# A change to a kernel

A Trainium2 kernel in Tile for eight cores. Each change is traced through the code before it is run; then its result is given, and at the end why.

## The inputs

From the reference program:

~~~python
kernel_name = 'mk_decoder_postln_d1_seqx_r4_14c534'
~~~

The reference program's inputs, by name, type and shape, before any split over the cores:

~~~text
x: bfloat16 [4, 512, 256]
ctx_1024: bfloat16 [4, 512, 256]
L0_attn_Wq: bfloat16 [256, 128]
L0_attn_Wk: bfloat16 [256, 128]
L0_attn_Wg1: bfloat16 [256, 16]
L0_attn_Wg2: bfloat16 [16, 128]
L0_attn_Wv: bfloat16 [256, 256]
L0_attn_Wg: bfloat16 [256, 256]
L0_attn_bg: bfloat16 [256]
L0_attn_Wo: bfloat16 [256, 256]
L0_xattn_W_q: bfloat16 [256, 256]
L0_xattn_W_k: bfloat16 [256, 256]
L0_xattn_W_v: bfloat16 [256, 256]
L0_xattn_W_o: bfloat16 [256, 256]
L0_xattn_b_o: bfloat16 [256]
L0_ffn_W_r: bfloat16 [256, 256]
L0_ffn_W_k: bfloat16 [256, 256]
L0_ffn_W_v: bfloat16 [256, 256]
L0_ffn_mu_r: bfloat16 [256]
L0_ffn_mu_k: bfloat16 [256]
~~~

## The kernel

This version passes the check below.

~~~python
import numpy as np
import concourse.bass as bass
import concourse.tile as tile
from concourse import mybir
from concourse.libnrt import PhysicalAddress, get_dma_mask_from_physical, logical_to_physical_core_id
BF = mybir.dt.bfloat16
F32 = mybir.dt.float32
ACTF = mybir.ActivationFunctionType
ALU = mybir.AluOpType
AX = mybir.AxisListType
GROUPS = [list(range(8))]
def input_shard_spec():
    b = (("core_a", "core_b"), None, None)
    return {"x": b, "ctx_1024": b}
def _consts():
    p = np.arange(128)
    ident = np.eye(128)
    ones = np.ones((128, 128))
    ones128 = np.full((128, 128), 1.0 / 128.0)
    later = (p[:, None] > p[None, :]).astype(np.float64)
    ind = (p[:, None] // 8 == np.arange(16)[None, :]).astype(np.float64)
    bd = (p[:, None] // 8 == np.arange(256)[None, :] // 16).astype(np.float64)
    return np.concatenate([ident, ones, ones128, later, ind, bd], axis=1)
def _np_bf16(a):
    import ml_dtypes
    return np.ascontiguousarray(a).astype(ml_dtypes.bfloat16)
def kernel(tc: tile.TileContext, ins: dict, outs: list) -> None:
    nc = tc.nc
    out = outs[0]
    cst_d = nc.inline_tensor(_np_bf16(_consts()), name="cst_tab")
    qm = (np.arange(128)[:, None] // 16 == np.arange(8)[None, :]).astype(np.float64)
    qmask_d = nc.inline_tensor(_np_bf16(np.repeat(qm[:, :, None], 128, axis=2)), name="qmask_tab")
    core = np.zeros((8, 128, 1))
    core[1::2] = 1.0
    core_d = nc.inline_tensor(core.astype(np.float32), name="core_tab")
    from contextlib import ExitStack
    V, A, G = nc.vector, nc.scalar, nc.gpsimd
    mm = nc.tensor.matmul
    with ExitStack() as es:
        sb = es.enter_context(tc.sbuf_pool(name="sb", bufs=1))
        ps2 = es.enter_context(tc.psum_pool(name="ps2", bufs=2))
        ps = es.enter_context(tc.psum_pool(name="ps", bufs=3))
        psa = es.enter_context(tc.psum_pool(name="psa", bufs=1))
        def S(shape, dt, name):
            return sb.tile(shape, dt, name=name)
        def P2(shape, name, dt=F32):
            return ps2.tile(shape, dt, name=name, tag="big")
        def P1(shape, name, dt=F32):
            return ps.tile(shape, dt, name=name, tag="one")
        def PA(shape, name, dt=F32):
            return psa.tile(shape, dt, name=name, tag="av")
        es.enter_context(tc.manual_schedule())
        todo = []
        def at(t, fn, *a):
            todo.append((t, len(todo), fn, a))
        epsc = S([128, 1], F32, "epsc")
        eps8 = S([128, 1], F32, "eps8")
        c40 = S([128, 1], F32, "c40")
        mhalf = S([128, 1], F32, "mhalf")
        G.memset(mhalf[:], -0.5)
        zero = S([128, 128], BF, "zero")
        wg1 = S([128, 2, 128], BF, "wg1")
        wg2 = S([128, 128], BF, "wg2")
        recv = S([128, 2], BF, "recv")
        every = [S([128, 8, 256], BF, f"every{T}") for T in range(2)]
        V.memset(wg1[:], 0.0)
        V.memset(wg2[:], 0.0)
        V.memset(epsc[:], 1e-5)
        V.memset(eps8[:], 8e-5)
        V.memset(c40[:], 40.0)
        V.memset(zero[:], 0.0)
        V.memset(recv[:], 0.0)
        rows = S([1, 8, 256], BF, "rows")
        x_d, c_d = ins["x"], ins["ctx_1024"]
        cst = S([128, 784], BF, "cst")
        xo = S([128, 2, 256], BF, "xo")
        xp = S([128, 2, 256], BF, "xp")
        ctx = S([128, 4, 256], BF, "ctx")
        flag = S([128, 1], F32, "flag")
        def wload(eng, name, cols, key):
            t = S([128, 2, cols], BF, name)
            eng.dma_start(out=t[:], in_=ins[key][:, :].rearrange("(n p) c -> p n c", p=128))
            return t
        def bload(eng, name, key):
            t = S([128, 256], BF, name)
            eng.dma_start(out=t[:], in_=ins[key][None, :].to_broadcast((128, 256)))
            return t
        wv = wload(nc.scalar, "wv", 256, "L0_attn_Wv")
        nc.scalar.dma_start(out=cst[:, 0:128], in_=cst_d[:, 0:128])
        nc.scalar.dma_start(out=wg1[:, :, 0:16], in_=ins["L0_attn_Wg1"][:, :].rearrange("(n p) c -> p n c", p=128))
        nc.scalar.dma_start(out=wg2[0:16, :], in_=ins["L0_attn_Wg2"][:, :])
        nc.scalar.preload_act_table_set("natural_log_exp_and_others")
        pid = nc.sync.partition_id()
        half = pid % 2
        nc.sync.dma_start(out=xo[:], in_=x_d[0, bass.ds(half * 256, 256), :].rearrange("(n p) c -> p n c", p=128))
        nc.sync.dma_start(out=xp[:], in_=x_d[0, 0:256, :].rearrange("(n p) c -> p n c", p=128))
        wk = wload(nc.sync, "wk", 128, "L0_attn_Wk")
        wq = wload(nc.sync, "wq", 128, "L0_attn_Wq")
        nc.sync.dma_start(out=flag[:], in_=core_d[bass.ds(pid, 1), :, :].rearrange("a p c -> p (a c)"))
        wg = wload(nc.sync, "wg", 256, "L0_attn_Wg")
        bg = bload(nc.sync, "bg", "L0_attn_bg")
        nc.sync.dma_start(out=ctx[:], in_=c_d[0].rearrange("(n p) c -> p n c", p=128))
        xwk = wload(nc.sync, "xwk", 256, "L0_xattn_W_k")
        xwv = wload(nc.sync, "xwv", 256, "L0_xattn_W_v")
        wo = wload(nc.sync, "wo", 256, "L0_attn_Wo")
        xwq = wload(nc.sync, "xwq", 256, "L0_xattn_W_q")
        bo = bload(nc.sync, "bo", "L0_xattn_b_o")
        xwo = wload(nc.sync, "xwo", 256, "L0_xattn_W_o")
        fwr = wload(nc.sync, "fwr", 256, "L0_ffn_W_r")
        fwk = wload(nc.sync, "fwk", 256, "L0_ffn_W_k")
        fwv = wload(nc.sync, "fwv", 256, "L0_ffn_W_v")
        mu = S([128, 2, 2], BF, "mu")
        qmask = S([128, 8, 128], BF, "qmask")
        nc.gpsimd.dma_start(out=cst[:, 128:784], in_=cst_d[:, 128:784])
        with nc.allow_non_contiguous_dma(reason="256 two-byte values each"):
            nc.gpsimd.dma_start(out=mu[:, 0, :], in_=ins["L0_ffn_mu_r"].rearrange("(n p) -> p n", p=128))
            nc.gpsimd.dma_start(out=mu[:, 1, :], in_=ins["L0_ffn_mu_k"].rearrange("(n p) -> p n", p=128))
        nc.gpsimd.dma_start(out=qmask[:], in_=qmask_d[:, :, :])
        ident = cst[:, 0:128]
        ones = cst[:, 128:256]
        ones128 = cst[:, 256:384]
        later = cst[:, 384:512]
        ind = cst[:, 512:528]
        bdm = cst[:, 528:784]
        va = S([128, 4, 16, 17], BF, "va")
        G.memset(va[:, :, :, 16:17], 1.0)
        def transpose(dst, src):
            nc.tensor.transpose(dst, src, ident)
        psum = {}
        def tsl(T):
            return slice(T * 128, (T + 1) * 128)
        def transposes(src, j, name):
            pt = psum[name] = P1([128, 2, 256], name, BF)
            for i in range(2):
                for c in range(2):
                    transpose(pt[:, c, i * 128 : (i + 1) * 128], src[:, j + i, c * 128 : (c + 1) * 128])
        wvc = S([128, 2, 256], BF, "wvc")
        wvm = S([128, 32], F32, "wvm")
        wvr = S([128, 2, 16, 16, 8], BF, "wvr")
        def head_means():
            V.tensor_reduce(wvm[:], wv[:].rearrange("p c (h v) -> p (c h) v", v=16), AX.X, ALU.add)
            V.tensor_scalar(wvm[:], wvm[:], 1.0 / 16.0, None, ALU.mult)
        def centre(c):
            V.tensor_tensor(
                wvc[:, c, :].rearrange("p (h v) -> p h v", v=16),
                wv[:, c, :].rearrange("p (h v) -> p h v", v=16),
                wvm[:, 16 * c : 16 * c + 16].unsqueeze(2).to_broadcast((128, 16, 16)),
                ALU.subtract,
            )
        def replicate(eng, c, b):
            eng.tensor_copy(
                out=wvr[:, c, 8 * b : 8 * b + 8],
                in_=wvc[:, c, :].rearrange("p (h v) -> p v h", v=16)[:, 8 * b : 8 * b + 8, :].unsqueeze(3).to_broadcast((128, 8, 16, 8)),
            )
        wg1T = S([128, 256], BF, "wg1T")
        wgg = S([128, 2, 128], BF, "wgg")
        def g1t():
            p = psum["g1"] = P1([128, 256], "g1p", BF)
            for c in range(2):
                transpose(p[:, c * 128 : (c + 1) * 128], wg1[:, c, :])
        def g12():
            p = psum["g12"] = P1([128, 2, 128], "ggp")
            for c in range(2):
                mm(p[:, c, :], lhsT=wg1T[:, c * 128 : (c + 1) * 128], rhs=wg2[:], start=True, stop=True)
        xoT = S([128, 2, 256], BF, "xoT")
        xpT = S([128, 2, 256], BF, "xpT")
        qkT = S([128, 2, 256], BF, "qkT")
        ga = S([128, 2, 128], F32, "ga")
        lown = S([128, 2, 128], F32, "lown")
        g = S([128, 2, 128], F32, "g")
        gz = S([128, 8, 128], F32, "gz")
        def lanes(name, w_, T):
            p = psum[name, T] = P1([128, 128], name)
            for c in range(2):
                mm(p[:], lhsT=w_[:, c, :], rhs=xoT[:, c, tsl(T)], start=c == 0, stop=c == 1)
        def lcopy(name, i, T):
            A.copy(out=qkT[:, i, tsl(T)], in_=psum[name, T][:])
        def gates_a(T):
            A.activation(ga[:, T, :], psum["kg", T][:], ACTF.Abs)
        def gates_a2(T):
            A.activation(ga[:, T, :], ga[:, T, :], ACTF.Exp, scale=-1.0)
        def gates_b(T):
            A.activation(ga[:, T, :], ga[:, T, :], ACTF.Ln, bias=1.0)
        def gates_c(T):
            V.scalar_tensor_tensor(lown[:, T, :], psum["kg", T][:], 0.0, ga[:, T, :], ALU.min, ALU.subtract)
        def gates_d(T):
            A.activation(g[:, T, :], lown[:, T, :], ACTF.Exp, scale=1.0 / 16.0)
        def gates_rep():
            G.memset(gz[:, :, 0:1], 0.0)
            G.tensor_copy(out=gz[:, :, 1:128], in_=g[:, 1, 1:128].unsqueeze(1).to_broadcast((128, 8, 127)))
        vrs = S([128, 2, 2, 8, 128], BF, "vrs")
        u = S([128, 2, 2, 8, 128], BF, "u")
        st = S([128, 2, 2, 8, 128], BF, "st")
        w = S([128, 2, 2, 8, 128], BF, "w")
        def values(name, T, b, j0=0, n=8):
            vr = psum[name] = P2([128, n, 128], name)
            for j in range(n):
                for c in range(2):
                    mm(vr[:, j, :], lhsT=wvr[:, c, 8 * b + j0 + j].rearrange("p h k -> p (h k)"), rhs=xoT[:, c, tsl(T)], start=c == 0, stop=c == 1)
        def vcopy(name, T, b):
            A.copy(out=vrs[:, T, b], in_=psum[name][:])
        def umul(eng, T, b, j0=0, n=8, name=None):
            src = psum[name][:] if name else vrs[:, T, b, j0 : j0 + n]
            eng.tensor_tensor(u[:, T, b, j0 : j0 + n], src, qkT[:, 0, tsl(T)].unsqueeze(1).to_broadcast((128, n, 128)), ALU.mult)
        def wmul(eng, T, b, j0=0, n=8):
            eng.tensor_tensor(w[:, T, b, j0 : j0 + n], st[:, T, b, j0 : j0 + n], qkT[:, 1, tsl(T)].unsqueeze(1).to_broadcast((128, n, 128)), ALU.mult)
        def scan(T, b, j, n=1):
            V.tensor_tensor_scan(
                st[:, T, b, j : j + n, :].rearrange("p j f -> p (j f)"),
                g[:, T, :] if n == 1 else gz[:, 0:n, :].rearrange("p j f -> p (j f)"),
                u[:, T, b, j : j + n, :].rearrange("p j f -> p (j f)"),
                0.0,
                ALU.mult,
                ALU.add,
            )
        at(2.6, head_means)
        at(3.5, centre, 0)
        at(3.5, g1t)
        at(3.9, lambda: V.tensor_copy(out=wg1T[:], in_=psum["g1"][:]))
        at(4.0, replicate, G, 0, 0)
        at(4.1, centre, 1)
        at(4.3, g12)
        at(4.45, replicate, V, 1, 0)
        at(4.5, transposes, xo, 0, "xoTp")
        at(5.0, lambda: V.tensor_copy(out=wgg[:], in_=psum["g12"][:]))
        at(5.0, replicate, G, 0, 1)
        at(5.1, transposes, xp, 0, "xpTp")
        at(5.15, lambda: A.copy(out=xoT[:, :, 128:256], in_=psum["xoTp"][:, :, 128:256]))
        at(5.4, lambda: V.tensor_copy(out=xoT[:, :, 0:128], in_=psum["xoTp"][:, :, 0:128]))
        at(5.45, lambda: V.tensor_copy(out=xpT[:], in_=psum["xpTp"][:]))
        at(5.6, lanes, "kg", wgg, 1)
        at(5.7, lanes, "k", wk, 1)
        at(5.8, replicate, V, 1, 1)
        at(5.85, values, "vr10a", 1, 0, 0, 4)
        at(5.9, gates_a, 1)
        at(5.9, gates_a2, 1)
        at(6.4, lcopy, "k", 0, 1)
        at(6.5, gates_b, 1)
        at(6.9, gates_c, 1)
        at(7.0, umul, V, 1, 0, 0, 4, "vr10a")
        at(7.1, gates_d, 1)
        at(7.3, values, "vr10b", 1, 0, 4, 4)
        at(7.5, gates_rep)
        at(7.8, scan, 1, 0, 0)
        at(7.8, scan, 1, 0, 1)
        at(7.8, scan, 1, 0, 2)
        at(7.8, scan, 1, 0, 3)
        at(8.9, umul, V, 1, 0, 4, 4, "vr10b")
        at(9.7, scan, 1, 0, 4)
        at(9.7, scan, 1, 0, 5)
        at(9.7, scan, 1, 0, 6)
        at(9.7, scan, 1, 0, 7)
        at(8.2, values, "vr11", 1, 1)
        at(9.1, vcopy, "vr11", 1, 1)
        at(10.0, lanes, "q", wq, 1)
        at(10.6, lcopy, "q", 1, 1)
        at(10.4, umul, G, 1, 1, 4, 4)
        at(11.5, umul, G, 1, 1, 0, 4)
        at(12.8, wmul, G, 1, 0)
        at(14.9, scan, 1, 1, 0, 4)
        at(12.4, scan, 1, 1, 4, 4)
        at(16.0, wmul, V, 1, 1)
        tm = [(1, 0), (1, 1), (0, 0)]
        gt = S([128, 3, 128], F32, "gt")
        ltok = S([128, 3, 128], BF, "ltok")
        vt = S([128, 3, 256], BF, "vt")
        er = S([128, 3, 128], F32, "er")
        kt = S([128, 3, 128], BF, "kt")
        dec = S([128, 2, 128], F32, "dec")
        qd = S([128, 3, 128], BF, "qd")
        bds = S([128, 2, 256], BF, "bds")
        def tokens(name, w_, pool):
            p = psum[name] = pool([128, 3, 128], name)
            for i, (a, n) in enumerate(tm):
                for c in range(2):
                    mm(p[:, i, :], lhsT=(xoT, xpT)[a][:, c, tsl(n)], rhs=w_[:, c, :], start=c == 0, stop=c == 1)
        def tvalues(i):
            a, n = tm[i]
            p = psum["vp%d" % i] = P1([128, 256], "vp")
            for c in range(2):
                mm(p[:], lhsT=(xoT, xpT)[a][:, c, tsl(n)], rhs=wvc[:, c, :], start=c == 0, stop=c == 1)
        def tvcopy(i):
            p = psum["vp%d" % i]
            if tm[i][0]:
                A.activation(vt[:, i, :], p[:], ACTF.Copy, scale=flag[:])
            else:
                A.copy(out=vt[:, i, :], in_=p[:])
        def tgates_a():
            A.activation(gt[:], psum["kt"][:], ACTF.Abs)
        def tgates_a2():
            A.activation(gt[:], gt[:], ACTF.Exp, scale=-1.0)
        def tgates_a3():
            A.activation(gt[:], gt[:], ACTF.Ln, bias=1.0)
        def tgates_b():
            V.scalar_tensor_tensor(ltok[:], psum["kt"][:], 0.0, gt[:], ALU.min, ALU.subtract)
        def suffix():
            rp = psum["rp"] = P1([128, 3, 128], "rp")
            mm(rp[:, 0, :], lhsT=later, rhs=ltok[:, 0, :], start=True, stop=False)
            mm(rp[:, 0, :], lhsT=ones, rhs=ltok[:, 1, :], start=False, stop=True)
            mm(rp[:, 1, :], lhsT=later, rhs=ltok[:, 1, :], start=True, stop=True)
            mm(rp[:, 2, :], lhsT=later, rhs=ltok[:, 2, :], start=True, stop=True)
        def states():
            stp = psum["st"] = P1([128, 2, 256], "stp")
            mm(stp[:, 0, :], lhsT=kt[:, 0, :], rhs=vt[:, 0, :], start=True, stop=False)
            mm(stp[:, 0, :], lhsT=kt[:, 1, :], rhs=vt[:, 1, :], start=False, stop=True)
            mm(stp[:, 1, :], lhsT=kt[:, 2, :], rhs=vt[:, 2, :], start=True, stop=True)
        def decay(T):
            V.tensor_tensor_scan(dec[:, T, :], g[:, T, :], zero[:], 1.0, ALU.mult, ALU.add)
        def qdecay(T):
            G.tensor_tensor(qd[:, T, :], dec[:, T, :], qkT[:, 1, tsl(T)], ALU.mult)
        at(6.9, tokens, "kt", wgg, P1)
        at(7.6, tgates_a)
        at(7.6, tgates_a2)
        at(7.6, tgates_a3)
        at(8.85, tgates_b)
        at(9.2, suffix)
        at(9.6, tokens, "kp", wk, PA)
        at(10.2, lambda: A.activation(er[:], psum["rp"][:], ACTF.Exp, scale=1.0 / 16.0))
        for i in range(3):
            at(10.3 + i * 0.3, tvalues, i)
            at(10.8 + i * 0.4, tvcopy, i)
        at(12.0, lambda: V.tensor_tensor(kt[:], psum["kp"][:], er[:], ALU.mult))
        at(12.2, states)
        at(13.5, lambda: V.tensor_tensor(bds[:], psum["st"][:], bdm.unsqueeze(1).to_broadcast((128, 2, 256)), ALU.mult))
        at(11.3, lanes, "kg", wgg, 0)
        at(11.4, lanes, "k", wk, 0)
        at(11.5, lanes, "q", wq, 0)
        at(11.9, gates_a, 0)
        at(11.9, gates_a2, 0)
        at(12.3, gates_b, 0)
        at(12.35, lcopy, "k", 0, 0)
        at(12.36, lcopy, "q", 1, 0)
        at(12.7, gates_c, 0)
        at(12.8, gates_d, 0)
        at(14.0, decay, 1)
        at(14.1, decay, 0)
        at(14.2, qdecay, 1)
        at(14.25, qdecay, 0)
        at(15.85, lambda: A.activation(qd[:, 2, :], qd[:, 1, :], ACTF.Copy, scale=dec[:, 0, 127:128]))
        at(12.3, values, "vr00", 0, 0)
        at(15.0, vcopy, "vr00", 0, 0)
        at(13.5, values, "vr01", 0, 1)
        at(17.3, vcopy, "vr01", 0, 1)
        at(16.0, umul, G, 0, 0, 0, 4)
        at(17.95, umul, G, 0, 0, 4, 4)
        at(19.0, umul, G, 0, 1, 0, 4)
        at(20.35, umul, G, 0, 1, 4, 4)
        ez = S([128, 2, 256], F32, "ez")
        zc = S([128, 2, 256], F32, "zc")
        gate = S([128, 2, 256], F32, "gate")
        def gate_mm(T):
            zp = psum["z%d" % T] = P1([128, 256], "zp")
            for c in range(2):
                mm(zp[:], lhsT=xoT[:, c, tsl(T)], rhs=wg[:, c, :], start=c == 0, stop=False)
            mm(zp[:], lhsT=ones128, rhs=bg[:], start=False, stop=True)
        def gate_a(T):
            A.activation(zc[:, T, :], psum["z%d" % T][:], ACTF.Relu, bias=c40[:])
        def gate_a2(T):
            A.activation(ez[:, T, :], zc[:, T, :], ACTF.Exp, scale=-1.0, bias=c40[:])
        def gate_b(T):
            A.activation(ez[:, T, :], ez[:, T, :], ACTF.Ln, bias=1.0)
        def gate_b2(T):
            A.activation(ez[:, T, :], ez[:, T, :], ACTF.Exp, scale=-1.0)
        def gate_out(T):
            V.scalar_tensor_tensor(gate[:, T, :], zc[:, T, :], 40.0, ez[:, T, :], ALU.subtract, ALU.mult)
        at(12.2, gate_mm, 1)
        at(12.9, gate_a, 1)
        at(12.9, gate_a2, 1)
        at(16.15, gate_b, 1)
        at(16.15, gate_b2, 1)
        at(16.8, gate_out, 1)
        at(21.6, gate_mm, 0)
        at(22.9, gate_a, 0)
        at(22.9, gate_a2, 0)
        at(24.0, gate_b, 0)
        at(24.0, gate_b2, 0)
        at(25.8, gate_out, 0)
        x2 = S([128, 2, 256], BF, "x2")
        x2T = S([128, 2, 260], BF, "x2T")
        x1s = S([128, 2, 256], BF, "x1s")
        qbds = S([128, 2, 2, 8, 128], BF, "qbds")
        mvs, rss, st6s = {}, {}, {}
        POW = ("t0l1", "t1l2")
        def ln_stats(yp, name, n=128):
            st6 = S([n, 6], F32, name + "6")
            mvs[name] = S([n, 2], F32, name + "mv")
            st6s[name] = st6
            V.bn_stats(out=st6[:], in_=yp)
        def ln_aggr(name):
            V.bn_aggr(out=mvs[name][:], in_=st6s[name][:])
            if name in POW:
                V.tensor_scalar(mvs[name][:, 1:2], mvs[name][:, 1:2], 1e-5, None, ALU.add)
        def ln_rs(name):
            n = mvs[name].shape[0]
            rs = rss[name] = S([n, 1], F32, name + "rs")
            if name in POW:
                G.tensor_tensor(rs[:], mvs[name][:, 1:2], mhalf[0:n], ALU.pow)
                return
            A.activation(rs[:], mvs[name][:, 1:2], ACTF.Ln, bias=epsc[0:n])
        def ln_rs2(name):
            if name not in POW:
                A.activation(rss[name][:], rss[name][:], ACTF.Exp, scale=-0.5)
        def ln_out(yp, name, dst):
            V.tensor_scalar(dst, yp, mvs[name][:, 0:1], rss[name][:], ALU.subtract, ALU.mult)
        def transpose_tile(src, name):
            pt = psum[name] = P1([128, 2, 128], name, BF)
            for c in range(2):
                transpose(pt[:, c, :], src[:, c * 128 : (c + 1) * 128])
        sqs = S([128, 2, 256], F32, "sqs")
        ss = S([128, 2, 16], F32, "ss")
        ogs = S([128, 2, 256], F32, "ogs")
        ogn = S([128, 2, 256], BF, "ogn")
        ogT = S([128, 2, 2, 128], BF, "ogT")
        x1T = S([128, 2, 2, 128], BF, "x1T")
        qs = S([128, 2, 2, 128], BF, "qs")
        def o_mm(T):
            op = psum["o%d" % T] = P1([128, 256], "op")
            opv = op[:].rearrange("p (h v) -> p h v", v=16)
            mm(op[:], lhsT=qd[:, T, :], rhs=bds[:, T, :], start=True, stop=False, skip_group_check=True)
            if T == 1:
                mm(op[:], lhsT=qd[:, 2, :], rhs=bds[:, 0, :], start=False, stop=False, skip_group_check=True)
            for b in range(2):
                for j in range(8):
                    mm(opv[:, :, 8 * b + j], lhsT=w[:, T, b, j, :], rhs=ind, start=False, stop=True, skip_group_check=True)
        def o_sq(T):
            op = psum["o%d" % T]
            A.activation(sqs[:, T, :], op[:], ACTF.Square)
        def o_sum(T):
            V.tensor_reduce(ss[:, T, :], sqs[:, T, :].rearrange("p (h v) -> p h v", v=16), AX.X, ALU.add)
        def o_gate(T):
            V.tensor_tensor(ogs[:, T, :], psum["o%d" % T][:], gate[:, T, :], ALU.mult)
        def o_rs(T):
            A.activation(ss[:, T, :], ss[:, T, :], ACTF.Ln, scale=1.0 / 16.0, bias=eps8[:])
        def o_rs2(T):
            A.activation(ss[:, T, :], ss[:, T, :], ACTF.Exp, scale=-0.5)
        def o_norm(T):
            V.tensor_tensor(
                ogn[:, T, :].rearrange("p (h v) -> p h v", v=16),
                ogs[:, T, :].rearrange("p (h v) -> p h v", v=16),
                ss[:, T, :].unsqueeze(2).to_broadcast((128, 16, 16)),
                ALU.mult,
            )
        def y1_mm(T):
            yp = psum["y1%d" % T] = P1([128, 256], "y1")
            mm(yp[:], lhsT=ident, rhs=xo[:, T, :], start=True, stop=False)
            for c in range(2):
                mm(yp[:], lhsT=ogT[:, T, c, :], rhs=wo[:, c, :], start=False, stop=c == 1)
        def q_mm(T):
            qp = psum["q%d" % T] = P1([128, 2, 128], "qp")
            for d in range(2):
                for c in range(2):
                    mm(qp[:, d, :], lhsT=xwq[:, c, d * 128 : (d + 1) * 128], rhs=x1T[:, T, c, :], start=c == 0, stop=c == 1)
        def q_bd(T, d):
            V.tensor_tensor(qbds[:, T, d], qmask[:], qs[:, T, d, :].unsqueeze(1).to_broadcast((128, 8, 128)), ALU.mult)
        def evac(copy, dst, name):
            copy(out=dst, in_=psum[name][:])
        def y1_stats(T):
            ln_stats(psum["y1%d" % T][:], "t%dl1" % T)
        def y2_stats(T):
            ln_stats(psum["y2%d" % T][:], "t%dl2" % T)
        def y1_aggr(T):
            ln_aggr("t%dl1" % T)
        def y2_aggr(T):
            ln_aggr("t%dl2" % T)
        also = {o_sum: o_gate, o_rs: o_rs2, y1_stats: y1_aggr, y2_stats: y2_aggr, ln_rs: ln_rs2}
        def tail(T, copy, times):
            n = "t%d" % T
            steps = [
                (o_mm, T),
                (o_sq, T),
                (o_sum, T),
                (o_rs, T),
                (o_norm, T),
                (transpose_tile, ogn[:, T, :], n + "og"),
                (evac, copy, ogT[:, T], n + "og"),
                (y1_mm, T),
                (y1_stats, T),
                (ln_rs, n + "l1"),
                (lambda: ln_out(psum["y1%d" % T][:], n + "l1", x1s[:, T, :]),),
                (transpose_tile, x1s[:, T, :], n + "x1"),
                (evac, copy, x1T[:, T], n + "x1"),
                (q_mm, T),
                (evac, copy, qs[:, T], "q%d" % T),
                (q_bd, T, 0),
                (q_bd, T, 1),
            ]
            assert len(steps) == len(times)
            for t, (fn, *a) in zip(times, steps):
                at(t, fn, *a)
                if fn in also:
                    at(t, also[fn], *a)
        tail(1, A.copy, [16.7, 17.0, 17.3, 17.65, 18.0, 18.4, 18.7, 19.0, 19.6, 20.1, 20.4, 21.0, 21.3, 21.6, 22.0, 22.3, 22.9])
        at(17.7, scan, 0, 0, 0)
        at(18.4, scan, 0, 0, 1)
        at(18.4, scan, 0, 0, 2)
        at(18.4, scan, 0, 0, 3)
        at(18.4, scan, 0, 0, 4)
        at(20.1, scan, 0, 0, 5)
        at(20.9, scan, 0, 0, 6)
        at(20.9, scan, 0, 0, 7)
        at(21.5, scan, 0, 1, 0)
        at(21.5, scan, 0, 1, 1)
        at(21.5, wmul, G, 0, 0)
        at(23.5, scan, 0, 1, 2)
        at(23.5, scan, 0, 1, 3)
        at(23.5, scan, 0, 1, 4)
        at(23.5, scan, 0, 1, 5)
        at(23.5, scan, 0, 1, 6)
        at(23.5, scan, 0, 1, 7)
        at(25.6, wmul, V, 0, 1)
        def warm_tile():
            psum["warm"] = PA([128, 512], "warm")
        def warm():
            if "warm" not in psum:
                warm_tile()
            mm(psum["warm"][:], lhsT=ident, rhs=wvr[:, 0, 0:4].rearrange("p a h k -> p (a h k)"), start=True, stop=True, skip_group_check=True)
        for t in (17.1, 17.2, 18.45, 18.5, 19.15, 19.3, 19.35, 21.1, 21.15, 21.4, 21.9, 22.0, 22.05, 22.1):
            at(t, warm)
        ctxT = S([128, 2, 512], BF, "ctxT")
        kcT = S([128, 2, 512], BF, "kcT")
        def kc_mm(d):
            p = psum["kc%d" % d] = P1([128, 512], "kcp")
            for c in range(2):
                mm(p[:], lhsT=xwk[:, c, d * 128 : (d + 1) * 128], rhs=ctxT[:, c, :], start=c == 0, stop=c == 1)
        def vc_mm(k):
            p = psum["vc%d" % k] = P1([128, 256], "vcp")
            for c in range(2):
                mm(p[:], lhsT=ctxT[:, c, k * 128 : (k + 1) * 128], rhs=xwv[:, c, :], start=c == 0, stop=c == 1)
        def vc_copy(k):
            A.copy(out=va[:, k, :, 0:16], in_=psum["vc%d" % k][:].rearrange("p (h v) -> p h v", v=16))
        for i, j in enumerate((0, 2)):
            at(14.6 + i * 0.1, transposes, ctx, j, "ctxTp%d" % i)
            at((18.2, 18.95)[i], lambda j=j, i=i: A.copy(out=ctxT[:, :, j * 128 : (j + 2) * 128], in_=psum["ctxTp%d" % i][:]))
        for d in range(2):
            at((19.45, 20.15)[d], kc_mm, d)
            at((20.1, 20.6)[d], lambda d=d: A.copy(out=kcT[:, d, :], in_=psum["kc%d" % d][:]))
        for k in range(4):
            at((20.8, 21.7, 22.1, 22.5)[k], vc_mm, k)
            at((21.5, 22.3, 22.55, 22.8)[k], vc_copy, k)
        muf = S([128, 2, 2], F32, "muf")
        omu = S([128, 2, 2], F32, "omu")
        wmix = S([128, 2, 2, 2, 256], BF, "wmix")
        wvT = S([128, 2, 256], BF, "wvT")
        fT = S([128, 2, 2, 256], BF, "fT")
        def mu_prep():
            G.tensor_copy(out=muf[:], in_=mu[:])
            G.tensor_scalar(omu[:], muf[:], -1.0, 1.0, ALU.mult, ALU.add)
        def f_tr(i, wf):
            pt = psum["f%d" % i] = P1([128, 2, 256], "fwt", BF)
            for d in range(2):
                for c in range(2):
                    transpose(pt[:, c, d * 128 : (d + 1) * 128], wf[:, d, c * 128 : (c + 1) * 128])
        def f_scale(i, j):
            for c in range(2):
                V.tensor_scalar(wmix[:, i, j, c, :], fT[:, i, c, :], (muf, omu)[j][:, i, c : c + 1], None, ALU.mult)
        at(24.0, mu_prep)
        for i, wf in ((0, fwr), (1, fwk), (2, fwv)):
            t = (35.6, 36.4, 40.0)[i]
            at(t, f_tr, i, wf)
            at(t + 0.3, evac, V.tensor_copy, fT[:, i] if i < 2 else wvT[:], "f%d" % i)
            if i < 2:
                at(t + 0.7, f_scale, i, 0)
                at(t + 0.7, f_scale, i, 1)
        units = [(T, d, k) for T in (1, 0) for d in range(2) for k in range(4)]
        pts = {}
        def scores(n):
            T, d, k = units[n]
            scp = psum["s%d" % n] = P2([128, 8, 128], "scp")
            for hh in range(2):
                mm(scp[:, 4 * hh : 4 * hh + 4, :], lhsT=kcT[:, d, k * 128 : (k + 1) * 128], rhs=qbds[:, T, d, 4 * hh : 4 * hh + 4, :], start=True, stop=True)
        def expo(n):
            pts[n] = sb.tile([128, 8, 128], BF, name="pt", tag="pt", bufs=6)
            A.activation(pts[n][:], psum["s%d" % n][:], ACTF.Exp, scale=0.25)
        def av(n):
            T, d, k = units[n]
            if d + k == 0:
                psum["av%d" % T] = PA([128, 16, 17], "av")
            for h in range(8):
                mm(psum["av%d" % T][:, 8 * d + h, :], lhsT=pts[n][:, h, :], rhs=va[:, k, 8 * d + h, :], start=d + k + h == 0, stop=k == 3, skip_group_check=True)
        E1, E0 = 23.9, 33.0
        for n in range(16):
            t = E1 + 0.95 * n if n < 8 else E0 + 0.95 * (n - 8)
            at(t, expo, n)
            at(t - (1.2 if n < 2 else 0.9), scores, n)
            at(t + 0.95 if n < 8 else max(t + 0.95, 36.7 + 0.01 * n), av, n)
        tail(0, V.tensor_copy, [26.4, 26.65, 26.9, 27.6, 27.9, 28.3, 28.5, 28.7, 29.1, 29.6, 29.9, 30.4, 30.6, 30.9, 31.2, 31.5, 32.1])
        mbd = S([128, 2, 8, 16], BF, "mbd")
        pq = S([128, 2, 512], BF, "pq")
        nmax = S([128, 1], BF, "nmax")
        safe_f = S([1, 1], F32, "safe_f")
        safe = S([1, 1], mybir.dt.int32, "safe")
        reg = {}
        def m_mm():
            p = psum["m"] = P1([128, 2, 8, 16], "mq")
            for d in range(2):
                for c in range(2):
                    blk = xwq[:, c, d * 128 : (d + 1) * 128]
                    mm(p[:, d].rearrange("p h v -> p (h v)"), lhsT=blk, rhs=blk, start=c == 0, stop=c == 1)
        def m_mask():
            V.tensor_tensor(mbd[:], psum["m"][:], qmask[:, :, 0:16].unsqueeze(1).to_broadcast((128, 2, 8, 16)), ALU.mult)
        def kn_mm(d):
            p = psum["kn%d" % d] = P1([128, 512], "kn")
            mm(p[:], lhsT=mbd[:, d].rearrange("p h v -> p (h v)"), rhs=kcT[:, d, :], start=True, stop=True)
        def kn_mul(d):
            V.tensor_tensor(pq[:, d, :], psum["kn%d" % d][:], kcT[:, d, :], ALU.mult)
        def kn_sum():
            p = psum["n2"] = P1([128, 4, 2, 8], "n2")
            for k in range(4):
                for d in range(2):
                    mm(p[:, k, d, :], lhsT=pq[:, d, k * 128 : (k + 1) * 128], rhs=qmask[:, :, 0], start=True, stop=True)
        def kn_max():
            V.tensor_reduce(nmax[:], psum["n2"][:].rearrange("p k d h -> p (k d h)"), AX.X, ALU.max)
        def kn_t():
            p = psum["nt"] = P1([1, 128], "nt")
            mm(p[:], lhsT=nmax[:], rhs=ident, start=True, stop=True)
        def kn_cmp():
            V.tensor_reduce(safe_f[:], psum["nt"][:], AX.X, ALU.max)
        def kn_cmp2():
            V.tensor_scalar(safe[:], safe_f[:], 324.0, None, ALU.is_le)
        ENG = (mybir.EngineType.PE, mybir.EngineType.Activation, mybir.EngineType.DVE)
        def kn_load():
            reg["safe"] = nc.values_load(safe[0:1, 0:1], engines=ENG, min_val=0, max_val=1, skip_runtime_bounds_check_because="a comparison's result")
        at(27.4, m_mm)
        at(28.05, m_mask)
        at(32.0, kn_mm, 0)
        at(32.7, kn_mul, 0)
        at(32.9, kn_mm, 1)
        at(33.4, kn_mul, 1)
        at(34.0, kn_sum)
        at(34.3, kn_max)
        at(34.6, kn_t)
        at(34.8, kn_cmp)
        at(34.8, kn_cmp2)
        at(35.2, kn_load)
        negm = S([128, 128], BF, "negm")
        negmT = S([128, 128], BF, "negmT")
        mrow = S([128, 16], F32, "mrow")
        mbk = S([128, 2, 8, 128], BF, "mbk")
        def exact(T):
            pool = P1 if T else P2
            for d in range(2):
                for h in range(8):
                    p = pool([128, 512], "qk")
                    mm(p[:], lhsT=qbds[:, T, d, h, :], rhs=kcT[:, d, :], start=True, stop=True)
                    V.tensor_reduce(mrow[:, 8 * d + h : 8 * d + h + 1], p[:], AX.X, ALU.max)
            V.memset(negm[:], 0.0)
            V.tensor_scalar(negm[:, 0:16], mrow[:], -1.0, None, ALU.mult)
            p = pool([128, 128], "nm", BF)
            transpose(p[:], negm[:])
            V.tensor_copy(out=negmT[:], in_=p[:])
            for d in range(2):
                V.tensor_tensor(
                    mbk[:, d],
                    negmT[:].unsqueeze(1).to_broadcast((128, 8, 128)),
                    ident[:, 8 * d : 8 * d + 8].unsqueeze(2).to_broadcast((128, 8, 128)),
                    ALU.mult,
                )
            for d in range(2):
                for k in range(4):
                    for hh in range(2):
                        p = pool([128, 4, 128], "sx")
                        mm(p[:], lhsT=kcT[:, d, k * 128 : (k + 1) * 128], rhs=qbds[:, T, d, 4 * hh : 4 * hh + 4, :], start=True, stop=False)
                        mm(p[:], lhsT=ones, rhs=mbk[:, d, 4 * hh : 4 * hh + 4, :], start=False, stop=True)
                        pt = sb.tile([128, 4, 128], BF, name="px", tag="px", bufs=2)
                        A.activation(pt[:], p[:], ACTF.Exp, scale=0.25)
                        for h in range(4):
                            hd = 8 * d + 4 * hh + h
                            mm(psum["av%d" % T][:, hd, :], lhsT=pt[:, h, :], rhs=va[:, k, hd, :], start=d + k + hh + h == 0, stop=k == 3, skip_group_check=True)
        def guard(T):
            with tc.If(reg["safe"] == 0, preferred_fallthrough_block=False):
                exact(T)
        at(36.2, guard, 1)
        at(E0 + 0.95 * 8 + 0.25, guard, 0)
        at_ = S([128, 2, 256], BF, "at")
        atT = S([128, 2, 2, 128], BF, "atT")
        rc = S([128, 2, 16], F32, "rc")
        def a_norm(T):
            avp = psum["av%d" % T]
            V.reciprocal(rc[:, T, :], avp[:, :, 16])
            V.tensor_tensor(at_[:, T, :].rearrange("p (h v) -> p h v", v=16), avp[:, :, 0:16], rc[:, T, :].unsqueeze(2).to_broadcast((128, 16, 16)), ALU.mult)
        def y2_a(T):
            y2 = psum["y2%d" % T] = P1([128, 256], "y2")
            mm(y2[:], lhsT=ident, rhs=x1s[:, T, :], start=True, stop=False)
            mm(y2[:], lhsT=ones128, rhs=bo[:], start=False, stop=False)
        def y2_b(T):
            for c in range(2):
                mm(psum["y2%d" % T][:], lhsT=atT[:, T, c, :], rhs=xwo[:, c, :], start=False, stop=c == 1)
        def finish(T, times):
            n = "t%d" % T
            steps = [
                (a_norm, T),
                (transpose_tile, at_[:, T, :], n + "at"),
                (evac, V.tensor_copy, atT[:, T], n + "at"),
                (y2_a, T),
                (y2_b, T),
                (y2_stats, T),
                (ln_rs, n + "l2"),
                (lambda: ln_out(psum["y2%d" % T][:], n + "l2", x2[:, T, :]),),
                (transpose_tile, x2[:, T, :], n + "x2"),
                (evac, V.tensor_copy, x2T[:, :, 1 + T * 128 : 129 + T * 128], n + "x2"),
            ]
            assert len(steps) == len(times)
            for t, (fn, *a) in zip(times, steps):
                at(t, fn, *a)
                if fn in also:
                    at(t, also[fn], *a)
        finish(1, [36.3, 37.0, 37.3, 37.4, 37.7, 38.2, 38.7, 39.0, 39.6, 39.8])
        E = E0 + 0.95 * 8
        finish(0, [E + 0.5, E + 1.2, E + 1.5, E - 0.4, E + 1.7, E + 2.3, E + 3.0, E + 3.4, E + 4.0, E + 4.3])
        x3 = [S([128, 256], BF, f"x3{T}") for T in range(2)]
        x3row = S([1, 256], BF, "x3row")
        er_ = S([128, 2, 256], F32, "er_")
        kr = S([128, 2, 256], BF, "kr")
        ka = S([128, 2, 256], BF, "ka")
        y3T = S([128, 2, 256], BF, "y3T")
        G.memset(y3T[:, :, 128:129], 0.0)
        toks = (slice(0, 129), slice(129, 256))
        def f_tiles(T):
            if T:
                p = P1([128, 508], "frk")
                psum["r1"], psum["k1"] = (p[:, i * 254 : i * 254 + 254].rearrange("p (d f) -> p d f", d=2) for i in range(2))
            else:
                psum["r0"], psum["k0"] = P2([128, 2, 129], "fr")[:], P2([128, 2, 129], "fk")[:]
        def f_mm(T, w_, d):
            if w_ and d == 0:
                f_tiles(T)
            p = psum["rk"[w_] + "%d" % T]
            for i in range(2):
                for c in range(2):
                    x_ = x2T[:, c, slice(toks[T].start + 1 - i, toks[T].stop + 1 - i)]
                    mm(p[:, d, :], lhsT=wmix[:, w_, i, c, d * 128 : (d + 1) * 128], rhs=x_, start=d + i + c == 0 and w_ * T == 0, stop=i + c == 2, skip_group_check=True)
        def f_relu(T):
            A.activation(kr[:, :, toks[T]], psum["k%d" % T], ACTF.Relu)
        def f_square(T):
            V.tensor_tensor(ka[:, :, toks[T]], kr[:, :, toks[T]], kr[:, :, toks[T]], ALU.mult)
        def sig_a(T):
            A.activation(er_[:, :, toks[T]], psum["r%d" % T], ACTF.Exp, scale=-1.0)
        def sig_b(T):
            V.tensor_scalar(er_[:, :, toks[T]], er_[:, :, toks[T]], 1e18, 1.0, ALU.min, ALU.add)
        def sig_c(T):
            A.activation(er_[:, :, toks[T]], er_[:, :, toks[T]], ACTF.Ln)
        def sig_d(T):
            A.activation(er_[:, :, toks[T]], er_[:, :, toks[T]], ACTF.Exp, scale=-1.0)
        def o3_mm(T):
            n = toks[T].stop - toks[T].start
            fp = psum["fo%d" % T] = P1([128, 2, n], "fo")
            for d in range(2):
                for c in range(2):
                    mm(fp[:, d, :], lhsT=wvT[:, c, d * 128 : (d + 1) * 128], rhs=ka[:, c, toks[T]], start=d + c == 0, stop=c == 1, skip_group_check=True)
        def y3_mul(T):
            V.tensor_tensor(y3T[:, :, toks[T]], psum["fo%d" % T][:], er_[:, :, toks[T]], ALU.mult)
        LN3 = {1: (128, 1, 128), 0: (128, 0, 0), 2: (1, 1, 128)}
        def y3_a(L):
            n, T, _ = LN3[L]
            yp = psum["y3%d" % L] = P1([n, 256], "y3")
            mm(yp[:], lhsT=ident[:, 0:n], rhs=x2[:, T, :], start=True, stop=False, skip_group_check=True)
        def y3_b(L):
            n, _, t0 = LN3[L]
            for c in range(2):
                mm(psum["y3%d" % L][:, c * 128 : (c + 1) * 128], lhsT=y3T[:, c, t0 : t0 + n], rhs=ident, start=False, stop=True, skip_group_check=True)
        def y3_stats(L):
            ln_stats(psum["y3%d" % L][:], "l3%d" % L, LN3[L][0])
        def y3_out(L):
            ln_out(psum["y3%d" % L][:], "l3%d" % L, x3row[:] if L == 2 else x3[L][:])
        F1, F = 44.0, E + 4.6
        for T, t in ((1, F1), (0, F)):
            for w_ in (1, 0):
                for d in range(2):
                    at(t + 0.1, f_mm, T, w_, d)
            at(t + 0.7, f_relu, T)
            at(t + 0.8, sig_a, T)
            at(t + 1.0, f_square, T)
            at(t + 1.2, sig_b, T)
            at(t + 1.3, o3_mm, T)
            at(t + 1.6, sig_c, T)
            at(t + 1.9, sig_d, T)
            at(t + 2.1, y3_mul, T)
        for L, t in ((1, F1), (0, F), (2, F + 0.2)):
            at(t + 1.9, y3_a, L)
            at(t + 2.4, y3_b, L)
            at(t + 2.7, y3_stats, L)
            at(t + 3.05, ln_aggr, "l3%d" % L)
            at(t + 3.1, ln_rs, "l3%d" % L)
            at(t + 3.15, ln_rs2, "l3%d" % L)
            at(t + 3.6, y3_out, L)
        at(F - 0.5, lambda: V.tensor_copy(out=x2T[:, :, 0], in_=recv[:]))
        lastc = S([128, 2], BF, "lastc")
        def phys(arm, r):
            return logical_to_physical_core_id(arm.logical - arm.logical % 8 + r, arm.node_id_4)
        def send(arm, to, dst, src, sem):
            me = phys(arm, arm.logical % 8)
            pa = PhysicalAddress.from_phys(phys(arm, to), node_id=arm.node_id_4)
            cc.remote_dma(dst, src, remote_sem=sem, pid=pa.pnc, routing_id=pa.rid, dma_engine_mask=get_dma_mask_from_physical(me, phys(arm, to)))
        def incs(arm, senders, to):
            return sum(get_dma_mask_from_physical(phys(arm, r), phys(arm, to)).bit_count() for r in senders)
        ov = out[:, :, :].rearrange("b (h t p) c -> t p (b h) c", h=2, p=128)
        def exchange_last():
            G.tensor_copy(out=lastc[:], in_=x2T[:, :, 256])
            for arm in tc.SwitchCoreId([mybir.EngineType.Pool]):
                r = arm.logical % 8
                if r % 2 == 0:
                    send(arm, r + 1, recv[:], lastc[:], cc.sems[0])
                else:
                    cc.wait_inc(cc.sems[0], incs(arm, [r - 1], r), acquire=[recv[:]])
        def gather(T):
            for arm in tc.SwitchCoreId([mybir.EngineType.Pool, mybir.EngineType.SP]):
                r = arm.logical % 8
                if r:
                    send(arm, 0, every[T][:, r, :], x3[T][:], cc.sems[1 + T])
                    if T == 0:
                        send(arm, 0, rows[:, r, :], x3row[:], cc.sems[3])
                else:
                    nc.sync.dma_start(out=ov[T, :, 0, :], in_=x3[T][:])
                    if T == 0:
                        nc.sync.dma_start(out=ov[1, 0:1, 0, :], in_=x3row[:])
                    cc.wait_inc(cc.sems[1 + T], incs(arm, range(1, 8), 0), acquire=[every[T][:]])
                    nc.sync.dma_start(out=ov[T, :, 1:8, :], in_=every[T][:, 1:8, :])
                    if T == 0:
                        cc.wait_inc(cc.sems[3], incs(arm, range(1, 8), 0), acquire=[rows[:]])
                        nc.sync.dma_start(out=ov[1, 0:1, 1:8, :], in_=rows[:, 1:8, :])
        at(40.1, exchange_last)
        at(F1 + 3.9, gather, 1)
        at(F + 4.2, gather, 0)
        cc = es.enter_context(tc.collective(replica_groups=GROUPS, shared_outs=[recv[:], every[0][:], every[1][:], rows[:]], sems=4))
        for t, i, fn, a in sorted(todo, key=lambda e: e[:2]):
            fn(*a)
~~~

## The check

Each version is built for the chip and then run in the instruction-level simulator with its race detector on. The run must end, and the outputs must be finite and agree with the reference within bounds. A version can fail by a data race, a semaphore race, a deadlock, NaN or inf, wrong values, a read of memory that it has not written, or a refusal by the build. The simulator fills memory that was never written with NaN and refuses most reads of bytes that still belong to an earlier tile. Tile gives a tile its slot at its first write; tiles of one tag take their slots in the order in which the code first writes them, while other ready work may be reordered; a deadlock over slots is found when the kernel is built.

## Change 1, to the kernel above

~~~diff
--- before.py
+++ after.py
@@ -728,7 +728,7 @@
             for i in range(2):
                 for c in range(2):
                     x_ = x2T[:, c, slice(toks[T].start + 1 - i, toks[T].stop + 1 - i)]
-                    mm(p[:, d, :], lhsT=wmix[:, w_, i, c, d * 128 : (d + 1) * 128], rhs=x_, start=d + i + c == 0 and w_ * T == 0, stop=i + c == 2, skip_group_check=True)
+                    mm(p[:, d, :], lhsT=wmix[:, w_, i, c, d * 128 : (d + 1) * 128], rhs=x_, start=i + c == 0, stop=i + c == 2, skip_group_check=True)
         def f_relu(T):
             A.activation(kr[:, :, toks[T]], psum["k%d" % T], ACTF.Relu)
         def f_square(T):
@@ -746,7 +746,7 @@
             fp = psum["fo%d" % T] = P1([128, 2, n], "fo")
             for d in range(2):
                 for c in range(2):
-                    mm(fp[:, d, :], lhsT=wvT[:, c, d * 128 : (d + 1) * 128], rhs=ka[:, c, toks[T]], start=d + c == 0, stop=c == 1, skip_group_check=True)
+                    mm(fp[:, d, :], lhsT=wvT[:, c, d * 128 : (d + 1) * 128], rhs=ka[:, c, toks[T]], start=c == 0, stop=c == 1, skip_group_check=True)
         def y3_mul(T):
             V.tensor_tensor(y3T[:, :, toks[T]], psum["fo%d" % T][:], er_[:, :, toks[T]], ALU.mult)
         LN3 = {1: (128, 1, 128), 0: (128, 0, 0), 2: (1, 1, 128)}
@@ -822,5 +822,26 @@
         at(F1 + 3.9, gather, 1)
         at(F + 4.2, gather, 0)
         cc = es.enter_context(tc.collective(replica_groups=GROUPS, shared_outs=[recv[:], every[0][:], every[1][:], rows[:]], sems=4))
-        for t, i, fn, a in sorted(todo, key=lambda e: e[:2]):
+        order = [
+            0, 1, 2, 3, 4, 5, 6, 7, 8, 9, 10, 11, 12, 13, 14, 15, 16, 17, 18, 19, 20, 21, 22, 23, 47, 24, 25,
+            26, 27, 48, 49, 50, 240, 270, 28, 37, 29, 32, 168, 30, 38, 64, 31, 39, 53, 33, 79, 51, 41, 67, 34,
+            40, 52, 68, 35, 36, 55, 69, 54, 81, 42, 45, 56, 80, 57, 59, 43, 44, 58, 60, 87, 82, 61, 65, 72,
+            74, 88, 138, 62, 73, 76, 46, 89, 70, 66, 75, 139, 90, 83, 93, 63, 78, 91, 140, 141, 99, 71, 331,
+            92, 84, 94, 100, 102, 152, 154, 101, 153, 248, 103, 120, 85, 142, 121, 155, 143, 122, 144, 104,
+            123, 95, 156, 105, 86, 124, 96, 158, 128, 157, 77, 145, 106, 125, 97, 107, 129, 146, 126, 159,
+            147, 108, 131, 127, 148, 109, 130, 160, 132, 149, 110, 150, 161, 111, 133, 162, 134, 112, 151,
+            113, 163, 135, 164, 114, 136, 115, 137, 116, 165, 117, 98, 166, 227, 118, 167, 228, 173, 230, 229,
+            180, 231, 183, 119, 232, 179, 233, 169, 249, 234, 182, 174, 235, 186, 236, 170, 185, 175, 189,
+            237, 188, 250, 238, 239, 192, 251, 191, 252, 241, 195, 253, 242, 194, 198, 243, 176, 244, 201,
+            171, 245, 254, 255, 181, 197, 184, 246, 187, 190, 193, 256, 196, 177, 200, 247, 204, 257, 258,
+            259, 172, 207, 203, 178, 206, 199, 202, 210, 209, 213, 212, 216, 215, 219, 218, 222, 225, 260,
+            262, 205, 221, 208, 211, 214, 217, 220, 263, 265, 264, 224, 223, 266, 267, 226, 261, 274, 275,
+            268, 277, 276, 269, 278, 271, 279, 272, 280, 281, 273, 282, 286, 332, 283, 288, 289, 284, 287,
+            291, 285, 298, 293, 290, 300, 295, 292, 301, 296, 299, 303, 294, 302, 305, 307, 304, 310, 297,
+            306, 308, 311, 317, 309, 312, 324, 318, 325, 313, 319, 314, 326, 315, 320, 327, 321, 316, 328,
+            322, 329, 323, 333, 330, 334,
+        ]
+        assert sorted(order) == list(range(len(todo)))
+        for i in order:
+            _, _, fn, a = todo[i]
             fn(*a)
~~~

### Trace

1. The diff, hunk by hunk.
 - `f_mm`: `start` changes from `d + i + c == 0 and w_ * T == 0` to `i + c == 0`. It touches tiles `fr`, `fk` (tag "big") and the shared `frk` (tag "one").
 - `o3_mm`: `start` changes from `d + c == 0` to `c == 0`, on tile `fo` (tag "one").
 - The last loop: the time sort is replaced by a literal `order` over `todo`. Every buffer, PSUM tag and collective call is issued in a new sequence.

2. `f_mm` flags. One call runs (i,c) = (0,0), (0,1), (1,0), (1,1) on `p[:, d, :]`, so a whole group is issued in one call. Does the start at d=1 spoil d=0? The Trainium skill's PSUM page says `first_mm` clears the bits of the 2 KiB bank but not the data. The d=0 group already has all four products, and nothing adds to it later. `fr` takes 2*129*4 = 1032 bytes and `frk` 508*4 = 2032 bytes, one bank each. This closes because no two groups are open at once.

3. `o3_mm`. For each d, c=0 starts and c=1 adds before d=1 begins. The same argument closes it.

4. Numbering `todo`. 0–46 is the first state work and 47–63 the token path. 64–98 holds the T=0 lanes and gates, and 99–119 is `tail(1)`. 120–137 is the T=0 scans with both `wmul`s, 138–151 `warm`, 152–167 the context, 168–178 the mixing weights. 179+3n, 180+3n and 181+3n are `expo`, `scores`, `av`, and 227–247 is `tail(0)`. 248–261 is the norm bound and the guards, 262–273 `finish(1)`, 274–285 `finish(0)`. 286–309 is the FFN, 310–330 the last norms. 331 is the `recv` copy, 332 `exchange_last`, 333 and 334 the gathers. That makes 335 entries.

5. First stretch: `0..23, 47, 24, ...`. 240 and 270 come very early. Are `rss["t0l1"]` and `rss["t1l2"]` missing then? `if name not in POW:` skips the body for both names, so both calls emit nothing.

6. Tag "one", three slots. After 39 the live tiles are `kt`, `kg0`, `q1`. 51 ends `kt` and 40 ends `q1` before 52 (`rp`) and 55 (`vp0`) fill to three. 54 and 56 then free two for 57 and 59. At 99 the live set is `q0`, `z0`, `o1`. In the middle, 106 holds `m`, `kc1`, `og`, with `kc0` ended by 157. 169 holds `m`, `f1`, `f0`; 249 ends `m` before 234. Near the end 277 holds the T=1 `y2`, `at` and the T=0 `y2`. 324 holds `y31`, `y30`, `y32`, after 309 ended `fo0`. The count never passes three.

7. Tag "big", two slots. 37 joins `vr10b`, and 32 frees that one. 79 and 81 hold `vr00` and `vr01`, which 80 and 82 end. `scores` runs at most two ahead of `expo`; 222 and 225 hold their tiles until 221 and 224. `exact(0)` at 261 comes after both, so its `P2` tiles find slots.

8. Tags "av" and "pt". `kp` ends at 61, before 138 makes `warm`; the last `warm`, 151, precedes 181. 262 reads `av1` before 205 makes `av0`, with guard 260 before 262. For `pt`, six are live after 194, and 181 precedes 197. Later `expo` 13 (218) makes six again, and 205 precedes 221. No slot cycle appears.

9. Data order of the scans and products. 43 follows scans 28–31 and 33–36. 46 follows 44 and 45. 130 follows 120–127, and 137 follows 128, 129, 131–136. 99 follows 43, 46, 63, 76, 78. 227 follows 77, 130, 137. Each `w` and `qd` exists before its matmul.

10. FFN order: `286, 332, 283, 288, 289, 284, 287`. Here `k1` d=0, then `r1` d=0 and d=1, then `k1` d=1 share `frk`. 286 runs with `w_` = 1 and d = 0, so `f_tiles` has set the names. By step 2 each group is complete before the next start. 290 follows 287 and 291 follows 289.

11. `y3T` column 128: 311 reads the zero from `G.memset(y3T[:, :, 128:129], 0.0)` before 309 writes `toks[0]`, which ends at 129. 325 follows 309 for the row redone by L=2. 333 follows 316, and 334 follows 323 and 330. These close.

12. Entry 331: `V.tensor_copy(out=x2T[:, :, 0], in_=recv[:])`. It now stands after 71, while 332 stands after 286. Who writes `recv` before that read? Only `V.memset(recv[:], 0.0)`. The neighbour's token arrives by `send(arm, r + 1, recv[:], lastc[:], cc.sems[0])`, and the odd core waits for it in `cc.wait_inc(..., acquire=[recv[:]])`, both inside 332. In the earlier time sort 332 was at 40.1 and 331 at F - 0.5 = 44.7, after the wait. Nothing copies `recv` again later.

13. Can the early copy still see the sent data? The sender's `lastc` comes from `x2T[:, :, 256]`, which 273 writes after attention. On the receiving core, the Pool wait is traced after the copy, so the copy carries no dependence on it. The traced program asks for the memset's zeros, and column 0 stays 0 on all odd cores.

14. Effect. For T=0, i=1, `slice(0, 129)` makes column 0 the previous token of local token 0. On odd cores that token should be the even core's last one. With zero instead, the `omu` half of both mixes vanishes for that token. `kr`, `er_` and row 0 of `x3[0]` change: the first row of the second half of every sequence. The values stay finite.

15. A race as well? The odd core's copy of `recv` and the peer's remote write have no printed wait between them. `cc` is entered before the loop, so a readiness signal given there would not cover the copy. Where that signal is placed is not printed, and the Trainium skill does not say.

16. Forecast. The accumulation flags, slots and remaining order hold. The `recv` copy moved ahead of the exchange is a fault on every schedule: zero replaces the neighbour's last token on the odd cores, and finite wrong rows follow. A reported race on `recv` is possible and would be met earlier, but rests on an unprinted signal, so wrong values rank first.

Verdict before the run: it gives wrong values (chance of passing: 6 in 100).

### Result

The version failed with a data race.

~~~text
concourse.bass_interp.WorkerRaceCondition: Worker process crashed during simulation: 2 (exit code 1), 8 (exit code 1)
Worker 2 raised bass_rust.RaceCondition: Multi-core race on recv_116: prior op issued by core 1, current op issued by core 0 (detected on core 1)
WRITE(recv_116) without proper synchronization with prior op READ(recv_116) which is core 1 DVE instruction #38, but this WRITE is only synchronized with core 1 DVE instructions through #7.
Prior Instruction I-483 : DVE TensorCopy wait:S[DMAHOSTGEN0_88]>=16 out=[dt.bfloat16@x2T_206_set:[[520, 128], [260, 2]]] in=[dt.bfloat16@recv_116_set:[[2, 128], [1, 2]]]  update:S[DVE_88]++1 layer=timed_kernel
Current Instruction I-1363 :  PL RemoteDMAHostgenTriggerAnt wait:S[monotonic_255]>=R[Pool_monotonic_255_cnt] out=[dt.bfloat16@recv_116_set:[[2, 128], [1, 2]]] in=[dt.bfloat16@lastc_243_set:[[2, 128], [1, 2]]] local_sem_update=SyncUpdate(sync_type='semaphore', id=129, ant_name='DMAHOSTGEN1_88', update_mode='sem-add-imm', update_value=16, update_reg=None) dma_engine_masks=[65535] alu_ops=[0] n_srcs=[1] n_dsts=[1] dst_core_ids=[5] dst_routing_ids=[0] dst_write_sems=[101] dst_write_sem_names=['collective_0_88'] src_core_ids=[256] src_read_sems=[256] src_read_sem_names=['']  layer=timed_kernel
Prior Instruction Traceback:
File "kernel.py", line 847, in kernel
fn(*a)
File "kernel.py", line 786, in <lambda>
at(F - 0.5, lambda: V.tensor_copy(out=x2T[:, :, 0], in_=recv[:]))
Current Instruction Traceback:
File "kernel.py", line 847, in kernel
fn(*a)
File "kernel.py", line 802, in exchange_last
send(arm, r + 1, recv[:], lastc[:], cc.sems[0])
File "kernel.py", line 793, in send
E
~~~

## Trying a fix

Steps 12, 13 and 15 found it: I-483, core 1's DVE #38, is entry 331's copy of `recv_116`; I-1363 is core 0's send in entry 332. DVE #7 is likely `V.memset(recv[:], 0.0)`, the seventh. A repair must trace 331 after 332 and before 298.

~~~diff
--- before.py
+++ after.py
@@ -827,5 +827,5 @@
             26, 27, 48, 49, 50, 240, 270, 28, 37, 29, 32, 168, 30, 38, 64, 31, 39, 53, 33, 79, 51, 41, 67, 34,
             40, 52, 68, 35, 36, 55, 69, 54, 81, 42, 45, 56, 80, 57, 59, 43, 44, 58, 60, 87, 82, 61, 65, 72,
-            74, 88, 138, 62, 73, 76, 46, 89, 70, 66, 75, 139, 90, 83, 93, 63, 78, 91, 140, 141, 99, 71, 331,
+            74, 88, 138, 62, 73, 76, 46, 89, 70, 66, 75, 139, 90, 83, 93, 63, 78, 91, 140, 141, 99, 71,
             92, 84, 94, 100, 102, 152, 154, 101, 153, 248, 103, 120, 85, 142, 121, 155, 143, 122, 144, 104,
             123, 95, 156, 105, 86, 124, 96, 158, 128, 157, 77, 145, 106, 125, 97, 107, 129, 146, 126, 159,
@@ -838,5 +838,5 @@
             262, 205, 221, 208, 211, 214, 217, 220, 263, 265, 264, 224, 223, 266, 267, 226, 261, 274, 275,
             268, 277, 276, 269, 278, 271, 279, 272, 280, 281, 273, 282, 286, 332, 283, 288, 289, 284, 287,
-            291, 285, 298, 293, 290, 300, 295, 292, 301, 296, 299, 303, 294, 302, 305, 307, 304, 310, 297,
+            291, 285, 331, 298, 293, 290, 300, 295, 292, 301, 296, 299, 303, 294, 302, 305, 307, 304, 310, 297,
             306, 308, 311, 317, 309, 312, 324, 318, 325, 313, 319, 314, 326, 315, 320, 327, 321, 316, 328,
             322, 329, 323, 333, 330, 334,
~~~

On odd cores the copy now follows `cc.wait_inc` with `acquire=[recv[:]]`, so it waits for the neighbour's token, and the only reader of column 0, the T=0 `f_mm` from 298 on, follows the copy. The even cores send without waiting for a peer's data, so no cycle arises. The list still holds 335 entries once each. The remaining risk is a second fault elsewhere in the new order; a recount of tag "one" near the end stays at three tiles. Chance of passing: 88 in 100.

The patched version passed the check.

The pass confirms that entry 331's place was the fault and that the rest of the new order and the accumulation flags get through the check; the patched version was not run on a chip. The patch cures the fault and gives up only the copy's early place in the list. Any place after 332 and before 298 keeps the order that the copy needs, for instance directly after 332, though no run tested that.

## Why change 1 failed

As called here, `cc.wait_inc` executes nothing and holds no engine: this core's later reads and writes of the buffer in `acquire=` wait for the count. Before the change the times 40.1 and `F - 0.5` kept the copy behind that line.

An odd core whose copy runs before the token arrives feeds the memset's zeros to column 0. On a chip that would give wrong values (not run).

The trace in hindsight. Steps 12 and 13 found the right lines; the ranking in step 16 went wrong. Step 13 calls the `wait_inc` a Pool wait, but here it only declares a count that later accesses of `recv` wait for. Step 16 takes zero as certain "on every schedule"; the copy and the remote write are unordered, so the code does not fix which value the copy reads. Step 13's "column 0 stays 0 on all odd cores" and the effect in step 14 rest on the same certainty; zero is only the value of a copy that runs before the token arrives. Step 16 put the race second because it "rests on an unprinted signal". Step 15 had already given the reason to rank it first: `cc = es.enter_context(tc.collective(...))` stands before the loop, so a readiness signal given there cannot cover a copy traced inside the loop.

No printed line orders the read before the remote write. A signal given after the copy could have done so, but the message shows that none did.

Step 16 rightly said that a race would be met earlier, yet it ranked wrong values first. Outputs are compared after the run, while the race detector stops during it, as the crashed workers show.

The trace's findings on accumulation flags, slots and the early no-op entries 240 and 270 agree with the code, and the patched version, which keeps all of these, passed.

To carry over. When a change reorders calls around a cross-core exchange, check that each local read that needs the sent data is still traced after the `wait_inc` that acquires the receive buffer. A local read or write of that buffer traced earlier is ordered against the remote write only if something that follows it, such as a readiness signal, holds the sender back. Where nothing does so, forecast the race before the wrong value, because the detector runs first.
